# Edge attention scores in the GNN phase moved from the vector engine to the tensor engine, through PSUM transposes

A Trainium2 kernel in raw Bass, reviewed for correctness before it was run.

## The reference

~~~python
import numpy as np
import jax
import jax.numpy as jnp
def _softmax(x, axis=-1):
    return jax.nn.softmax(x, axis=axis)
def _gelu(x):
    return jax.nn.gelu(x, approximate=True)
def _silu(x):
    return jax.nn.silu(x)
def _sigmoid(x):
    return jax.nn.sigmoid(x)
def _layernorm(x, axis=-1, eps=1e-05):
    m = jnp.mean(x, axis=axis, keepdims=True)
    v = jnp.var(x, axis=axis, keepdims=True)
    return (x - m) / jnp.sqrt(v + eps)
def _scatter_add(tgt, idx, src, axis=0):
    return tgt.at[idx].add(src)
def _segment_sum(src, seg, n):
    return jax.ops.segment_sum(src, seg, n)
kernel_name = 'mk_gnn_ffn_d1_gnn_r8_cc42c7'
def setup_inputs(seed: int=0):
    np.random.seed(seed)
    _w = jnp.asarray
    def _rec_inputs():
        import jax
        import jax.numpy as jnp
        _gk = jax.random.key(seed)
        x = -0.0003713 + 1 * jax.random.normal(jax.random.fold_in(_gk, 1), (6250, 256), jnp.float32)
        src = jax.random.randint(jax.random.fold_in(_gk, 2), (100000,), 0, 6250, jnp.int32)
        dst = jax.random.randint(jax.random.fold_in(_gk, 3), (100000,), 0, 6250, jnp.int32)
        _o = jnp.argsort(dst, stable=True)
        src = src[_o]
        dst = dst[_o]
        return (x, src, dst)
    x, src, dst = _rec_inputs()
    def _L0_gnn_setup():
        import jax, jax.numpy as jnp
        import numpy as np
        N_NODES = 6250
        N_EDGES = 100000
        IN_FEATS = 256
        OUT_FEATS = 256
        NUM_HEADS = 8
        FEATS_PER_HEAD = OUT_FEATS // NUM_HEADS
        LN_EPS = 1e-05
        key = jax.random.key(seed)
        ks = jax.random.split(key, 8)
        glorot = lambda k, shp: jax.random.normal(k, shp, jnp.float32) * np.sqrt(2.0 / (shp[0] + shp[-1]))
        return {'feat': jax.random.normal(ks[0], (N_NODES, IN_FEATS), jnp.float32), 'Wsrc': glorot(ks[1], (OUT_FEATS, IN_FEATS)), 'bsrc': jnp.zeros((OUT_FEATS,), jnp.float32), 'Wdst': glorot(ks[2], (OUT_FEATS, IN_FEATS)), 'bdst': jnp.zeros((OUT_FEATS,), jnp.float32), 'Wval': glorot(ks[3], (OUT_FEATS, IN_FEATS)), 'bval': jnp.zeros((OUT_FEATS,), jnp.float32), 'attn': glorot(ks[4], (1, NUM_HEADS, FEATS_PER_HEAD)), 'src': jax.random.randint(ks[5], (N_EDGES,), 0, N_NODES, jnp.int32), 'dst': jax.random.randint(ks[6], (N_EDGES,), 0, N_NODES, jnp.int32)}
    _L0_gnn_all = _L0_gnn_setup()
    _L0_gnn_in = {k: v for k, v in _L0_gnn_all.items() if k in ('Wsrc', 'bsrc', 'Wdst', 'bdst', 'Wval', 'bval', 'attn')}
    del _L0_gnn_all
    def _L0_ffn_setup():
        import jax, jax.numpy as jnp
        import numpy as np
        B, S, H, F, E, K = (8, 512, 256, 512, 16, 2)
        EPS = 1e-05
        key = jax.random.key(seed)
        ks = jax.random.split(key, 9)
        sc = 0.02
        return {'x': jax.random.normal(ks[0], (B, S, H), dtype=jnp.float32), 'gate_w': jax.random.normal(ks[1], (H, E), dtype=jnp.float32) * sc, 'gate_b': jnp.zeros((E,), dtype=jnp.float32), 'w1': jax.random.normal(ks[2], (E, H, F), dtype=jnp.float32) * sc, 'b1': jnp.zeros((E, F), dtype=jnp.float32), 'w2': jax.random.normal(ks[3], (E, F, H), dtype=jnp.float32) * sc, 'b2': jnp.zeros((E, H), dtype=jnp.float32), 'gamma': jnp.ones((H,), dtype=jnp.float32), 'beta': jnp.zeros((H,), dtype=jnp.float32)}
    _L0_ffn_all = _L0_ffn_setup()
    _L0_ffn_in = {k: v for k, v in _L0_ffn_all.items() if k in ('gate_w', 'gate_b', 'w1', 'b1', 'w2', 'b2', 'gamma', 'beta')}
    del _L0_ffn_all
    return {'x': x, 'src': src, 'dst': dst, 'L0_gnn_Wsrc': _L0_gnn_in['Wsrc'], 'L0_gnn_bsrc': _L0_gnn_in['bsrc'], 'L0_gnn_Wdst': _L0_gnn_in['Wdst'], 'L0_gnn_bdst': _L0_gnn_in['bdst'], 'L0_gnn_Wval': _L0_gnn_in['Wval'], 'L0_gnn_bval': _L0_gnn_in['bval'], 'L0_gnn_attn': _L0_gnn_in['attn'], 'L0_ffn_gate_w': _L0_ffn_in['gate_w'], 'L0_ffn_gate_b': _L0_ffn_in['gate_b'], 'L0_ffn_w1': _L0_ffn_in['w1'], 'L0_ffn_b1': _L0_ffn_in['b1'], 'L0_ffn_w2': _L0_ffn_in['w2'], 'L0_ffn_b2': _L0_ffn_in['b2'], 'L0_ffn_gamma': _L0_ffn_in['gamma'], 'L0_ffn_beta': _L0_ffn_in['beta']}
def reference(x, src, dst, L0_gnn_Wsrc, L0_gnn_bsrc, L0_gnn_Wdst, L0_gnn_bdst, L0_gnn_Wval, L0_gnn_bval, L0_gnn_attn, L0_ffn_gate_w, L0_ffn_gate_b, L0_ffn_w1, L0_ffn_b1, L0_ffn_w2, L0_ffn_b2, L0_ffn_gamma, L0_ffn_beta):
    import jax
    import jax.numpy as jnp
    def _L0_gnn_ref(feat, Wsrc, bsrc, Wdst, bdst, Wval, bval, attn, src, dst):
        import jax, jax.numpy as jnp
        import numpy as np
        N_NODES = 6250
        N_EDGES = 100000
        IN_FEATS = 256
        OUT_FEATS = 256
        NUM_HEADS = 8
        FEATS_PER_HEAD = OUT_FEATS // NUM_HEADS
        LN_EPS = 1e-05
        N = feat.shape[0]
        mu = jnp.mean(feat, axis=-1, keepdims=True)
        var = jnp.var(feat, axis=-1, keepdims=True)
        h = (feat - mu) / jnp.sqrt(var + LN_EPS)
        feat_src = (h @ Wsrc.T + bsrc).reshape(N, NUM_HEADS, FEATS_PER_HEAD)
        feat_dst = (h @ Wdst.T + bdst).reshape(N, NUM_HEADS, FEATS_PER_HEAD)
        feat_val = (h @ Wval.T + bval).reshape(N, NUM_HEADS, FEATS_PER_HEAD)
        e = jax.nn.silu(feat_src[src] + feat_dst[dst])
        score = jnp.einsum('ehf,xhf->eh', e, attn)
        smax = jax.ops.segment_max(score, dst, num_segments=N)
        a = jnp.exp(score - smax[dst])
        denom = jax.ops.segment_sum(a, dst, num_segments=N)
        a = a / denom[dst]
        msg = feat_val[src] * a[:, :, None]
        h_upd = jax.ops.segment_sum(msg, dst, num_segments=N)
        h_upd = h_upd.reshape(N, OUT_FEATS)
        h_upd = h_upd + h
        return jax.nn.silu(h_upd)
    def _L0_ffn_ref(x, gate_w, gate_b, w1, b1, w2, b2, gamma, beta):
        import jax, jax.numpy as jnp
        import numpy as np
        B, S, H, F, E, K = (8, 512, 256, 512, 16, 2)
        EPS = 1e-05
        gate_logits = x @ gate_w + gate_b
        topk_vals, topk_idx = jax.lax.top_k(gate_logits, K)
        topk_w = jax.nn.softmax(topk_vals, axis=-1)
        h = jax.nn.relu(jnp.einsum('bsh,ehf->bsef', x, w1) + b1)
        expert_out = jnp.einsum('bsef,efh->bseh', h, w2) + b2
        sel = jnp.take_along_axis(expert_out, topk_idx[:, :, :, None], axis=2)
        moe = jnp.sum(topk_w[..., None] * sel, axis=2)
        y = x + moe
        mu = jnp.mean(y, axis=-1, keepdims=True)
        var = jnp.var(y, axis=-1, keepdims=True)
        return (y - mu) / jnp.sqrt(var + EPS) * gamma + beta
    x = x + _L0_gnn_ref(_layernorm(x, axis=-1), L0_gnn_Wsrc, L0_gnn_bsrc, L0_gnn_Wdst, L0_gnn_bdst, L0_gnn_Wval, L0_gnn_bval, L0_gnn_attn, src, dst)
    x = x + _L0_ffn_ref(_layernorm(x, axis=-1)[None], L0_ffn_gate_w, L0_ffn_gate_b, L0_ffn_w1, L0_ffn_b1, L0_ffn_w2, L0_ffn_b2, L0_ffn_gamma, L0_ffn_beta)[0]
    return x
_drawn_inputs = setup_inputs
def setup_inputs(seed=0):
    import zlib
    import numpy as np
    out = dict(_drawn_inputs(seed))
    spreads = {'L0_gnn_bsrc': (0.0, 0.8),
     'L0_gnn_bdst': (0.0, 0.8),
     'L0_gnn_bval': (0.0, 0.1),
     'L0_ffn_gate_b': (0.0, 0.294),
     'L0_ffn_b1': (0.0, 0.8),
     'L0_ffn_b2': (0.0, 0.278),
     'L0_ffn_gamma': (1.0, 0.2),
     'L0_ffn_beta': (0.0, 0.1)}
    factors = {}
    for name, (base, spread) in spreads.items():
        noise = np.random.default_rng([zlib.crc32(name.encode()), seed]).standard_normal(out[name].shape)
        drawn = base * np.exp(spread * noise) if base else spread * noise
        out[name] = jnp.asarray(drawn.astype(out[name].dtype))
    for name, factor in factors.items():
        out[name] = (out[name] * factor).astype(out[name].dtype)
    return out
~~~

## The kernel before

This version passed the check below.

Parts that the change does not touch are left out, as marked.

~~~python
from contextlib import ExitStack
import concourse.bass as bass
from concourse import mybir
F32 = mybir.dt.float32
BF16 = mybir.dt.bfloat16
I32 = mybir.dt.int32
U32 = mybir.dt.uint32
ALU = mybir.AluOpType
ACT = mybir.ActivationFunctionType
AX = mybir.AxisListType
P = 128
BIG = 1e38
EPS = 1e-5
def build_gnn_moe(nc, x, src, dst, Wsrc, bsrc, Wdst, bdst, Wval, bval, attn,
                  gate_w, gate_b, w1, b1, w2, b2, gamma, beta, out):
    N, D = x.shape
    E = src.shape[0]
    H = attn.shape[1]
    FH = D // H
    NE, _, F = w1.shape
    KB = D // P
    FB = F // P
    NT = -(-N // P)
    LAST = N - (NT - 1) * P
    J = 7
    COLS = -(-E // (P * 2 * J)) * 2 * J
    GROUPS = COLS // J
    REC = D + 2 * H
    ACC = D + H
    M1 = J + 1
    TB = 7
    NBATCH = NT // TB
    S2 = 2 * NT
    MT = 2 * (-(-(2 * NT * P + NE * (P - 1)) // (2 * P)))
    assert NT == TB * NBATCH and (NT - 3) % 2 == 0 and COLS % (2 * J) == 0 and D == 256 and F == 512
    with ExitStack() as ctx:
        def sb(name, shape, dt=F32):
            return ctx.enter_context(nc.sbuf_tensor(name, shape, dt))
        def sem(name):
            return ctx.enter_context(nc.semaphore(name))
        def dram(name, shape, dt=F32):
            return nc.dram_tensor(name, shape, dt, kind="Internal").ap()
# ... lines 43 to 56 left out
        idx_dst = [sb(f"idx_dst{b}", [P, J], I32) for b in range(2)]
        sv = [sb(f"sv{b}", [P, J, 2 * D]) for b in range(2)]
        fd = [sb(f"fd{b}", [P, J, D]) for b in range(2)]
        th = sb("th", [P, J, D])
        msg = sb("msg", [P, J, ACC])
        rec = [sb(f"rec{b}", [P, J, REC]) for b in range(2)]
        carry = sb("carry", [P, ACC])
        hot_low = [sb(f"hot_low{b}", [P, J, P], BF16) for b in range(2)]
        hot_high = [sb(f"hot_high{b}", [P, J, NT], BF16) for b in range(2)]
        seg_mask = sb("seg_mask", [P, H * M1 + 1])
        score = sb("score", [P, H, M1])
        fmax = sb("fmax", [P, H * M1])
        smax = sb("smax", [P, H, M1])
        diff = sb("diff", [P, H, M1])
        wgt = sb("wgt", [P, H, M1])
        ident = sb("ident", [P, P])
        iota_p = sb("iota_p", [P, 1])
        iota_f = sb("iota_f", [P, P])
        iota_bf = sb("iota_bf", [P, P], BF16)
        attn_half = sb("attn_half", [P, D])
        stats = sb("stats", [P, NT, 6])
        mv = sb("mv", [P, NT, 2])
        rstd = sb("rstd", [P, NT])
        sd = sb("sd", [P, NT])
        ones_bf = sb("ones_bf", [P, P], BF16)
        before_bf = sb("before_bf", [P, P], BF16)
        upper = sb("upper", [P, P])
        ones = sb("ones", [P, P])
        head_of = sb("head_of", [H, D])
        prev_dst = sb("prev_dst", [P, 1], I32)
        chain = sb("chain", [P, 1])
        nflag = sb("nflag", [P, 8, NT])
        idx_last = sb("idx_last", [P, NT], I32)
        idx_tail = sb("idx_tail", [P, NT], I32)
        top_w = sb("top_w", [P, 2, NT])
        slot = sb("slot", [P, S2], I32)
        tile_expert = sb("tile_expert", [P, MT], I32)
        b1_of = sb("b1_of", [P, FB, MT])
        epsc = sb("epsc", [P, 1])
        bank = [ctx.enter_context(nc.psum_tensor(f"bank{k}", [P, 512], F32)) for k in range(8)]
        sv0f = sv[0][:, :, :].rearrange("p a b -> p (a b)")
        sv1f = sv[1][:, :, :].rearrange("p a b -> p (a b)")
        thf = th[:, :, :].rearrange("p a b -> p (a b)")
        wT = sv0f[:, 0:KB * 3 * D].rearrange("p (k o) -> p k o", k=KB)
        w_raw = sv0f[:, KB * 3 * D:2 * KB * 3 * D].rearrange("p (m k) -> p m k", k=D)
        bias3 = sv1f[:, 2048:2048 + 3 * D]
        stage = [sv1f[:, 768 * b:768 * b + 768] for b in range(2)]
        hT = [sv1f[:, 1536 + 256 * b:1792 + 256 * b].rearrange("p (k c) -> p k c", k=KB) for b in range(2)]
        h_row = [sv1f[:, 2816 + 256 * b:3072 + 256 * b] for b in range(2)]
        tailT = fd[0][:, :, :].rearrange("p a b -> p (a b)")
        aT = tailT[:, 0:KB * P].rearrange("p (k l) -> p k l", k=KB)
        mT = tailT[0:H, 256:384]
        dT = tailT[0:H, 384:512]
# ... lines 110 to 114 left out
        chain_wide = tailT[:, 1280:1408]
        accT = fd[1][:, 0, :].rearrange("p (k l) -> p k l", k=KB)
        tail_sb = msg[:, :, :].rearrange("p a b -> p (a b)")[:, 0:REC]
        no_tail = msg[:, :, :].rearrange("p a b -> p (a b)")[0:1, REC:2 * REC]
        node_rec = [sv0f[:, 0:TB * REC].rearrange("p (a b) -> p a b", a=TB),
                    sv1f[:, 0:TB * REC].rearrange("p (a b) -> p a b", a=TB)]
        node_car = rec
        u_sb = fd[0]
        moves = sv0f[:, 1904:2016].rearrange("p (a b) -> p a b", a=TB)
        moved = sv0f[:, 2016:2128].rearrange("p (a b) -> p a b", a=TB)
        nmax = sv0f[:, 2128:2184].rearrange("p (a b) -> p a b", a=TB)
        nden = sv0f[:, 2184:2240].rearrange("p (a b) -> p a b", a=TB)
        flat = lambda t: t[:, :, :].rearrange("p a b -> p (a b)")
        fd0f, fd1f, msgf, rec0f, rec1f = flat(fd[0]), flat(fd[1]), flat(msg), flat(rec[0]), flat(rec[1])
        W = NE * S2
        chosen = fd0f[:, 0:W].rearrange("p (e s) -> p e s", e=NE)
# ... lines 131 to 234 left out
        out_gathered = [sem(f"out_gathered{b}") for b in range(2)]
        got_used = sem("got_used")
        share_turned = sem("share_turned")
        share_kept = sem("share_kept")
        b2_ready = sem("b2_ready")
        y_var = sem("y_var")
        y_sd = sem("y_sd")
        out_ready = sem("out_ready")
        out_stored = [sem(f"out_stored{b}") for b in range(2)]
        p2 = sem("p2_vector_done")
        gathers_issued = sem("gathers_issued")
        gathered = [sem(f"gathered{b}") for b in range(2)]
        z_ready = sem("z_ready")
        tanh_ready = sem("tanh_ready")
        diff_ready = sem("diff_ready")
        wgt_ready = sem("wgt_ready")
        side_ready = sem("side_ready")
        msg_used = sem("msg_used")
        rec_ready = sem("rec_ready")
        rec_stored = [sem(f"rec_stored{b}") for b in range(2)]
        hot_ready = sem("hot_ready")
        hot_used = sem("hot_used")
        def node_tiles(eng, step):
            for t in range(3):
                step(t, t % 2, t >= 2)
            with eng.Fori(0, (NT - 3) // 2) as i:
                for k in range(2):
                    step(i * 2 + (3 + k), (3 + k) % 2, True)
        def expert_tiles(eng, step):
            for i in range(2):
                step(i, i, False, False)
            with eng.Fori(1, MT // 2 - 1) as p:
                for b in range(2):
                    step(p * 2 + b, b, True, False)
            for i in (MT - 2, MT - 1):
                step(i, i % 2, True, i == MT - 1)
        def edge_groups(eng, step):
            for b in range(2):
                step(0, b, True)
            with eng.Fori(1, GROUPS // 2) as i:
                for b in range(2):
                    step(i, b, False)
        @block.sync
        def _(sp):
            sp.wait_ge(x_padded, 1)
            for c in range(8):
                sp.dma_start(node_x[:, 6 * c:6 * c + 6, :],
                             x[768 * c:768 * c + 768, :].rearrange("(t p) d -> p t d", p=P)).then_inc(x_loaded, 16)
            sp.dma_start(node_x[0:LAST, NT - 1, :], x[(NT - 1) * P:N, :]).then_inc(x_loaded, 16)
            for m, W in enumerate((Wsrc, Wval, Wdst)):
                sp.dma_start(w_raw[:, 2 * m:2 * m + 2, :],
                             W.rearrange("(o p) k -> p o k", p=P)).then_inc(consts_loaded, 16)
            for m, bb in enumerate((bsrc, bval, bdst)):
                sp.dma_start(bias3[:, m * D:(m + 1) * D],
                             bb.rearrange("(a d) -> a d", a=1).to_broadcast([P, D])).then_inc(consts_loaded, 16)
            sp.dma_start(attn_half[:, :], attn.rearrange("a h f -> a (h f)").to_broadcast([P, D])).then_inc(consts_loaded, 16)
            sp.wait_ge(prev_set, 1)
            sp.dma_start(prev_dst[1:P, :], dst[0:(P - 1) * COLS].rearrange("(p j) -> p j", j=COLS)[:, COLS - 1:COLS],
                         allow_slow_non_contiguous=True).then_inc(prev_loaded, 16)
            sp.wait_ge(edges_padded, 2)
            full = E // COLS
            for arr, t in ((src, src_all), (dst, dst_all)):
                for a, z in ((0, 112), (112, full)):
                    sp.dma_start(t[a:z, 0:COLS], arr[a * COLS:z * COLS].rearrange("(p j) -> p j", j=COLS)).then_inc(edges_loaded, 16)
                sp.dma_start(t[full:full + 1, 0:E - full * COLS],
                             arr[full * COLS:E].rearrange("(p j) -> p j", p=1)).then_inc(edges_loaded, 16)
            sp.wait_ge(zeros_made, 1)
            zw = MT * D // 19
            sp.dma_start(expert_in.rearrange("(p r) d -> p (r d)", p=P).rearrange("p (a b) -> p a b", b=zw),
                         thf[:, 0:zw].unsqueeze(1).to_broadcast([P, 19, zw])).then_inc(zeros_stored, 16)
            def store_tile(t, s, again):
                sp.wait_ge(stage_ready, t + 1)
# ... lines 307 to 309 left out
            rv = records.rearrange("(p j) r -> p j r", p=P)
            def store_group(i, b, first):
                sp.wait_ge(side_ready, i * 2 + (b + 1))
                sp.wait_ge(rec_ready, i * 2 + (b + 1))
# ... lines 314 to 321 left out
            sp.dma_start(gate_w_sb, gate_w.rearrange("(k p) e -> p k e", p=P)).then_inc(ffn_loaded, 16)
            sp.dma_start(gate_b_sb, gate_b.rearrange("(a e) -> a e", a=1).to_broadcast([P, NE])).then_inc(ffn_loaded, 16)
            sp.dma_start(gamma_sb, gamma.rearrange("(a e) -> a e", a=1).to_broadcast([P, D])).then_inc(ffn_loaded, 16)
            sp.dma_start(beta_sb, beta.rearrange("(a e) -> a e", a=1).to_broadcast([P, D])).then_inc(ffn_loaded, 16)
            sp.dma_start(b1_sb, b1).then_inc(ffn_loaded, 16)
            sp.dma_start(b2_sb, b2).then_inc(ffn_loaded, 16)
# ... lines 328 to 337 left out
            def load_expert(i, b, again, last):
# ... lines 339 to 341 left out
                if again:
                    sp.wait_ge(hidden, i - 1)
                sp.dma_start(w1_sb[b].unsqueeze(1), w1[bass.ds(e, 1), :, :].rearrange("a (k p) f -> p a k f", p=P)).then_inc(w1_loaded[b], 16)
                if again:
                    sp.wait_ge(expert_done, i - 1)
                sp.dma_start(w2_sb[b].unsqueeze(1), w2[bass.ds(e, 1), :, :].rearrange("a (k p) f -> p a k f", p=P)).then_inc(w2_loaded[b], 16)
                if again:
                    store_eout(i - 2, b)
# ... lines 350 to 362 left out
        def _(pool):
            pool.memset(node_x[:, NT - 1, :], 0.0).then_inc(x_padded, 1)
            pool.memset(src_all[:, COLS - 352:], 0).then_inc(edges_padded, 1)
            pool.memset(dst_all[:, COLS - 352:], N).then_inc(edges_padded, 1)
            pool.memset(thf, 0.0).then_inc(zeros_made, 1)
            pool.memset(ident[:, :], 0.0).then_inc(consts_made, 1)
            pool.iota(iota_f[:, :], pattern=[[1, P]], base=0, channel_multiplier=0,
                      allow_small_or_imprecise_dtypes=True).then_inc(consts_made, 1)
            pool.iota(iota_p[:, :], pattern=[[1, 1]], base=0, channel_multiplier=1,
                      allow_small_or_imprecise_dtypes=True).then_inc(consts_made, 1)
            pool.memset(epsc[:, :], EPS).then_inc(consts_made, 1)
            pool.memset(upper[:, :], 1.0).then_inc(consts_made, 1)
            pool.memset(ones[:, :], 1.0).then_inc(consts_made, 1)
            pool.memset(head_of[:, :], 1.0).then_inc(consts_made, 1)
            pool.memset(prev_dst[:, :], -1).then_inc(prev_set, 1)
            pool.wait_ge(consts_made, 7)
            pool.affine_select(out=upper[:, :], in_=upper[:, :], compare_op=ALU.is_ge, fill=0.0,
                               base=0, pattern=[[1, P]], channel_multiplier=-1).then_inc(consts_made, 1)
            pool.affine_select(out=head_of[:, :], in_=head_of[:, :], compare_op=ALU.is_ge, fill=0.0,
                               base=0, pattern=[[1, D]], channel_multiplier=-FH).then_inc(consts_made, 1)
            pool.wait_ge(consts_made, 9)
            pool.affine_select(out=head_of[:, :], in_=head_of[:, :], compare_op=ALU.is_ge, fill=0.0,
                               base=FH - 1, pattern=[[-1, D]], channel_multiplier=FH).then_inc(consts_made, 1)
            pool.affine_select(out=ident[:, :], in_=ident[:, :], compare_op=ALU.not_equal, fill=1.0,
                               base=0, pattern=[[-1, P]], channel_multiplier=1).then_inc(consts_made, 1)
            pool.wait_ge(stage_stored[0], 16 * 2 * ((NT + 1) // 2))
            pool.wait_ge(stage_stored[1], 16 * 2 * (NT // 2))
            def gather_group(i, b, first):
                pool.wait_ge(idx_ready, i * 2 + (b + 1))
                pool.sem_inc(gathers_issued, 1)
                for j in range(J):
                    pool.indirect_dma_start(sv[b][:, j, :], None, sv_table,
                                            bass.IndirectOffsetOnAxis(idx_src[b][:, j:j + 1], 0)).then_inc(gathered[b], 16)
                    pool.indirect_dma_start(fd[b][:, j, :], None, d_table,
                                            bass.IndirectOffsetOnAxis(idx_dst[b][:, j:j + 1], 0)).then_inc(gathered[b], 16)
            edge_groups(pool, gather_group)
            pool.wait_ge(node_idx_ready, 2)
# ... lines 400 to 402 left out
            for c in range(NBATCH):
# ... lines 404 to 406 left out
                for k in range(TB):
                    t = c * TB + k
                    pool.indirect_dma_start(node_rec[b][:, k, :], None, records,
                                            bass.IndirectOffsetOnAxis(idx_last[:, t:t + 1], 0)).then_inc(node_gathered[b], 16)
                    pool.indirect_dma_start(node_car[b][:, k, :], None, lane_tails,
                                            bass.IndirectOffsetOnAxis(idx_tail[:, t:t + 1], 0)).then_inc(node_gathered[b], 16)
            pool.wait_ge(slot_ready, 1)
            pool.wait_ge(zeros_stored, 16)
            for s in range(S2):
                pool.indirect_dma_start(expert_in, bass.IndirectOffsetOnAxis(slot[:, s:s + 1], 0),
                                        node_h[:, s % NT, :], None).then_inc(tokens_sent, 16)
            for b in range(2):
                pool.wait_ge(eout_stored[b], 16 * (MT // 2))
            for c in range(NBATCH):
# ... lines 421 to 423 left out
                for k in range(TB):
                    for h in range(2):
                        s = h * NT + c * TB + k
                        pool.indirect_dma_start(got[b][h][:, k, :], None, expert_out,
                                                bass.IndirectOffsetOnAxis(slot[:, s:s + 1], 0)).then_inc(out_gathered[b], 16)
        @block.tensor
        def _(pe):
            pe.wait_ge(consts_made, 11)
            pe.wait_ge(consts_loaded, 16 * 7)
            for m in range(3):
                for k in range(KB):
                    for o in range(2):
                        ins = pe.transpose(bank[2 * m + k][:, o * P:(o + 1) * P],
                                           w_raw[:, 2 * m + o, k * P:(k + 1) * P], ident[:, :])
                    ins.then_inc(w_turned, 1)
            pe.wait_ge(w_kept, 6)
            def project(t, s, again):
                if again:
                    pe.wait_ge(hT_ready, t - 1)
                pe.wait_ge(row_ready, t + 1)
                for k in range(KB):
                    ins = pe.transpose(bank[s][:, k * P:(k + 1) * P], h_row[s][:, k * P:(k + 1) * P], ident[:, :])
                ins.then_inc(h_turned, 1)
                pe.wait_ge(hT_ready, t + 1)
                if again:
                    pe.wait_ge(stage_ready, t - 1)
                for k in range(KB):
                    pe.matmul(bank[2 + 2 * s][:, :], hT[s][:, k, :], wT[:, k, 0:2 * D], start=(k == 0), stop=(k == KB - 1))
                for k in range(KB):
                    ins = pe.matmul(bank[3 + 2 * s][:, 0:D], hT[s][:, k, :], wT[:, k, 2 * D:3 * D],
                                    start=(k == 0), stop=(k == KB - 1))
                ins.then_inc(projected, 1)
            node_tiles(pe, project)
            def count_group(i, b, first):
                pe.wait_ge(hot_ready, i * 2 + (b + 1))
                for j in range(J):
                    ins = pe.matmul(bank[6][:, 0:NT], hot_low[b][:, j, :], hot_high[b][:, j, :],
                                    start=(first and b == 0 and j == 0), stop=False, skip_group_check=True)
                ins.then_inc(hot_used, 1)
            edge_groups(pe, count_group)
            pe.wait_ge(degrees_kept, 1)
            pe.matmul(bank[7][:, 0:NT], upper[:, :], nflag[:, 0, :], start=True, stop=True)
            pe.matmul(bank[7][:, 64:64 + NT], ones[:, :], nflag[:, 0, :], start=True, stop=True).then_inc(degrees_summed, 1)
            pe.wait_ge(rec_ready, GROUPS)
            pe.wait_ge(side_ready, GROUPS)
            pe.wait_ge(chain_ready, 1)
            tail = rec[1][:, J - 1, :]
            pe.transpose(bank[0][0:H, 0:P], tail[:, ACC:REC], ident[:, :])
            pe.transpose(bank[0][0:H, P:2 * P], tail[:, D:ACC], ident[:, :])
            pe.transpose(bank[0][:, 2 * P:3 * P], chain_wide, ident[:, :])
            for k in range(KB):
                ins = pe.transpose(bank[1][:, k * P:(k + 1) * P], tail[:, k * P:(k + 1) * P], ident[:, :])
            ins.then_inc(tails_turned, 1)
            pe.wait_ge(lane_factors, 1)
            for k in range(KB):
                ins = pe.matmul(bank[2 + k][:, 0:2 * P], head_of[:, k * P:(k + 1) * P], lane_exp, start=True, stop=True)
            ins.then_inc(factors_wide, 1)
            pe.wait_ge(lanes_summed, 1)
            for k in range(KB):
                pe.transpose(bank[4][:, k * P:(k + 1) * P], accT[:, k, :], ident[:, :])
            pe.transpose(bank[4][:, D:D + H], lane_den, ident[0:H, 0:H])
            pe.transpose(bank[4][:, ACC:REC], lane_max, ident[0:H, 0:H]).then_inc(tails_back, 1)
            pe.wait_ge(ffn_loaded, 16 * 6)
            def gate(t, s, again):
                if again:
                    pe.wait_ge(yT_ready, t - 1)
                pe.wait_ge(y_row, t + 1)
                for k in range(KB):
                    ins = pe.transpose(bank[s][:, k * P:(k + 1) * P], h_row[s][:, k * P:(k + 1) * P], ident[:, :])
                ins.then_inc(y_turned, 1)
                pe.wait_ge(yT_ready, t + 1)
# ... lines 495 to 549 left out
            PREV_AGAIN = [False]
# ... lines 551 to 555 left out
            with pe.Fori(2, MT // 2 - 1) as p:
                for b in range(2):
                    expert_step(p * 2 + b, b, True, False)
            expert_step(MT - 2, 0, True, False)
            expert_step(MT - 1, 1, True, True)
            second_layer(MT - 1, 1, True)
            for t in range(NT):
                s = t % 2
                if t >= 2:
                    pe.wait_ge(share_kept, t - 1)
                pe.transpose(bank[s][0:NE, 0:P], share[:, t, :], ident[:, :]).then_inc(share_turned, 1)
                pe.wait_ge(share_kept, t + 1)
                if t >= 2:
                    pe.wait_ge(got_used, t - 1)
                pe.matmul(bank[2 + s][:, 0:D], share_t[:, s, :], b2_sb, start=True, stop=True).then_inc(b2_ready, 1)
        @block.scalar
        def _(act):
# ... lines 573 to 579 left out
            def keep_hT(t, s, again):
                if again:
                    act.wait_ge(h_turned, t - 1)
                act.wait_ge(h_normed, t + 1)
                act.copy(h_row[s], node_h[:, t, :]).then_inc(row_ready, 1)
                if again:
                    act.wait_ge(projected, t - 1)
                act.wait_ge(h_turned, t + 1)
                act.copy(hT[s].rearrange("p k c -> p (k c)"), bank[s][:, 0:2 * P]).then_inc(hT_ready, 1)
            node_tiles(act, keep_hT)
            def edge_group(i, b, first):
                act.wait_ge(z_ready, i * 2 + (b + 1))
                act.activation(th[:, :, :], fd[b][:, :, :], ACT.Tanh, scale=0.5).then_inc(tanh_ready, 1)
                if not first:
                    act.wait_ge(rec_stored[b], i * 16)
                act.wait_ge(diff_ready, i * 2 + (b + 1))
                act.activation(wgt[:, :, :], diff[:, :, :], ACT.Exp).then_inc(wgt_ready, 1)
                act.copy(rec[b][:, :, ACC:REC].rearrange("p j h -> p h j"), smax[:, :, 1:M1]).then_inc(side_ready, 1)
            edge_groups(act, edge_group)
            act.wait_ge(lane_moves, 1)
            act.activation(lane_exp, lane_exp, ACT.Exp).then_inc(lane_moved, 1)
            for c in range(NBATCH):
                act.wait_ge(moves_ready, c + 1)
                act.activation(moved, moves, ACT.Exp).then_inc(moved_ready, 1)
                act.wait_ge(u_ready, c + 1)
                act.activation(th[:, :, :], u_sb[:, :, :], ACT.Tanh, scale=0.5).then_inc(u_tanh, 1)
            act.wait_ge(var_ready, 3)
            act.activation(sd[:, :], mv[:, :, 1], ACT.Sqrt, bias=epsc[:, 0:1]).then_inc(sd_ready, 1)
# ... lines 608 to 620 left out
            def keep_tokT(i, b, again):
# ... lines 622 to 624 left out
                act.copy(tokT[b].rearrange("p k c -> p (k c)"), bank[b][:, 0:2 * P]).then_inc(tokT_ready, 1)
            keep_tokT(0, 0, False)
            def act_step(i, b, again, last):
                if not last:
# ... lines 629 to 649 left out
        def _(dve):
            n0 = [0]
            def link(ins):
                n0[0] += 1
                ins.then_inc(p0, 1)
                dve.wait_ge(p0, n0[0])
            dve.wait_ge(x_loaded, 16 * 9)
            def tile_stats(v, i):
                for k in range(TB):
                    ins = dve.bn_stats(stats[:, i * TB + k, :], v[:, i * TB + k, :])
                link(ins)
                for k in range(TB):
                    ins = dve.bn_aggr(mv[:, i * TB + k, :], stats[:, i * TB + k, :])
# ... lines 663 to 666 left out
            dve.wait_ge(sd_ready, 1)
            link(dve.reciprocal(rstd[:, :], sd[:, :]))
            for i in range(NBATCH):
                for t in range(i * TB, (i + 1) * TB):
                    ins = dve.tensor_scalar(node_h[:, t, :], node_x[:, t, :], mv[:, t, 0:1], rstd[:, t:t + 1],
                                            ALU.subtract, ALU.mult)
                link(ins)
                ins = tile_stats(node_h, i)
            ins.then_inc(var_ready, 1)
            dve.wait_ge(sd_ready, 2)
            link(dve.reciprocal(rstd[:, :], sd[:, :]))
            with dve.Fori(0, NT) as t:
                dve.tensor_scalar(node_h[:, t, :], node_h[:, t, :], mv[:, t, 0:1], rstd[:, bass.ds(t, 1)],
                                  ALU.subtract, ALU.mult).then_inc(h_normed, 1)
            dve.wait_ge(edges_loaded, 16 * 6)
            dve.wait_ge(zeros_stored, 16)
            link(dve.memset(same[:, 0:1], 0.0))
            link(dve.tensor_tensor(same[:, 1:COLS], dst_all[:, 1:COLS], dst_all[:, 0:COLS - 1], ALU.is_equal))
            low_i = thf[:, 0:COLS].bitcast(I32)
            link(dve.tensor_single_scalar(low_i, dst_all[:, 0:COLS], P - 1, op=ALU.bitwise_and))
            link(dve.tensor_copy(dst_low[:, :], low_i))
            link(dve.tensor_single_scalar(low_i, dst_all[:, 0:COLS], 7, op=ALU.arith_shift_right))
            link(dve.tensor_copy(dst_high[:, :], low_i))
            dve.wait_ge(consts_made, 11)
            link(dve.tensor_copy(iota_bf[:, :], iota_f[:, :]))
            dve.wait_ge(consts_loaded, 16 * 7)
            link(dve.tensor_scalar(attn_half[:, :], attn_half[:, :], 0.5, None, ALU.mult))
            link(dve.memset(seg_mask[:, :], -BIG))
            link(dve.memset(smax[:, :, :], 0.0))
            link(dve.memset(rec[1][:, :, :], 0.0))
            dve.wait_ge(prev_loaded, 16)
            dve.tensor_tensor(nflag[:, 1, 0:1], dst_all[:, 0:1], prev_dst[:, :], ALU.is_equal)
            link(dve.tensor_reduce(nflag[:, 2, 0:1], same[:, 1:COLS], AX.X, ALU.min))
            link(dve.tensor_tensor(chain[:, :], nflag[:, 1, 0:1], nflag[:, 2, 0:1], ALU.mult))
            def add_bias(t, s, again):
                dve.wait_ge(projected, t + 1)
                if again:
                    dve.wait_ge(stage_stored[s], half(t) * 32)
                dve.tensor_tensor(stage[s][:, 0:2 * D], bank[2 + 2 * s][:, :], bias3[:, 0:2 * D], ALU.add)
# ... lines 706 to 708 left out
                half = lambda t: t // 2
                add_bias(t, t % 2, t >= 2)
            with dve.Fori(0, (NT - 3) // 2) as i:
                for k in range(2):
                    half = lambda t: i + (3 + k) // 2
                    add_bias(i * 2 + (3 + k), (3 + k) % 2, True)
            dve.wait_ge(stage_stored[0], 16 * 2 * ((NT + 1) // 2))
            dve.wait_ge(stage_stored[1], 16 * 2 * (NT // 2))
            for b in range(2):
                link(dve.tensor_copy(idx_src[b][:, :], src_all[:, b * J:(b + 1) * J]))
                dve.tensor_copy(idx_dst[b][:, :], dst_all[:, b * J:(b + 1) * J]).then_inc(idx_ready, 1)
            dve.wait_ge(idx_ready, 2)
            STEPS = 13 + J - 1
            def edge_group(i, b, first):
                g1 = i * 2 + (b + 1)
                col = i * (2 * J) + b * J
                n = [0]
                def mark(ins):
                    n[0] += 1
                    ins.then_inc(e0, 1)
                def done():
                    dve.wait_ge(e0, i * (2 * STEPS) + (b * STEPS + n[0]))
                dve.wait_ge(gathered[b], i * (16 * 2 * J) + 16 * 2 * J)
                dve.tensor_tensor(fd[b][:, :, :], fd[b][:, :, :], sv[b][:, :, 0:D], ALU.add).then_inc(z_ready, 1)
                mark(dve.tensor_scalar(seg_mask[:, 0:H * M1].rearrange("p (h j) -> p h j", h=H)[:, :, 1:M1],
                                       same[:, bass.ds(col, J)].unsqueeze(1).to_broadcast([P, H, J]),
                                       BIG, -BIG, ALU.mult, ALU.add))
                mark(dve.tensor_copy(score[:, :, 0:1], smax[:, :, J:M1]))
                if not first:
                    dve.wait_ge(hot_used, g1 - 2)
                mark(dve.tensor_tensor(hot_high[b][:, :, :],
                                       iota_bf[:, 0:NT].unsqueeze(1).to_broadcast([P, J, NT]),
                                       dst_high[:, bass.ds(col, J)].unsqueeze(2).to_broadcast([P, J, NT]), ALU.is_equal))
                dve.tensor_tensor(hot_low[b][:, :, :],
                                  iota_bf[:, :].unsqueeze(1).to_broadcast([P, J, P]),
                                  dst_low[:, bass.ds(col, J)].unsqueeze(2).to_broadcast([P, J, P]),
                                  ALU.is_equal).then_inc(hot_ready, 1)
                dve.wait_ge(z_ready, g1)
                mark(dve.tensor_tensor(sv[b][:, :, 0:D], fd[b][:, :, :],
                                       attn_half[:, :].unsqueeze(1).to_broadcast([P, J, D]), ALU.mult))
                done()
                dve.wait_ge(tanh_ready, g1)
                mark(dve.scalar_tensor_tensor(out=th[:, :, :], in0=th[:, :, :], scalar=1.0, in1=sv[b][:, :, 0:D],
                                              op0=ALU.add, op1=ALU.mult))
                done()
                mark(dve.tensor_reduce(score[:, :, 1:M1].rearrange("p h j -> p j h"),
                                       th[:, :, :].rearrange("p j (h f) -> p j h f", h=H), AX.X, ALU.add))
                done()
                mark(dve.tensor_tensor_scan(fmax[:, :], seg_mask[:, 0:H * M1],
                                            score[:, :, :].rearrange("p h j -> p (h j)"), 0.0, ALU.add, ALU.max))
                done()
                if not first or b:
                    dve.wait_ge(side_ready, g1 - 1)
                mark(dve.tensor_tensor_scan(smax[:, :, :].rearrange("p h j -> p (h j)")[:, ::-1],
                                            seg_mask[:, 1:H * M1 + 1][:, ::-1],
                                            fmax[:, ::-1], 0.0, ALU.add, ALU.max))
                done()
                dve.tensor_tensor(diff[:, :, :], score[:, :, :], smax[:, :, :], ALU.subtract).then_inc(diff_ready, 1)
                dve.wait_ge(wgt_ready, g1)
                mark(dve.tensor_tensor(msg[:, :, 0:D].rearrange("p j (h f) -> p j h f", h=H),
                                       sv[b][:, :, D:2 * D].rearrange("p j (h f) -> p j h f", h=H),
                                       wgt[:, :, 1:M1].rearrange("p h j -> p j h").unsqueeze(3).to_broadcast([P, J, H, FH]),
                                       ALU.mult))
                mark(dve.tensor_copy(msg[:, :, D:ACC], wgt[:, :, 1:M1].rearrange("p h j -> p j h")))
                mark(dve.tensor_tensor(carry[:, 0:D].rearrange("p (h f) -> p h f", h=H),
                                       rec[1 - b][:, J - 1, 0:D].rearrange("p (h f) -> p h f", h=H),
                                       wgt[:, :, 0:1].to_broadcast([P, H, FH]), ALU.mult))
                mark(dve.tensor_tensor(carry[:, D:ACC], rec[1 - b][:, J - 1, D:ACC],
                                       wgt[:, :, 0], ALU.mult))
                done()
                mark(dve.tensor_copy(idx_src[b][:, :], src_all[:, bass.ds(col + 2 * J, J)] if not first else
                                     src_all[:, (b + 2) * J:(b + 3) * J]))
                done()
                dve.tensor_copy(idx_dst[b][:, :], dst_all[:, bass.ds(col + 2 * J, J)] if not first else
                                dst_all[:, (b + 2) * J:(b + 3) * J]).then_inc(idx_ready, 1)
                if not first:
                    dve.wait_ge(rec_stored[b], i * 16)
                for j in range(J):
# ... lines 787 to 793 left out
                    else:
                        ins.then_inc(rec_ready, 1)
                        dve.wait_ge(rec_ready, g1)
                assert n[0] == STEPS, n[0]
            edge_groups(dve, edge_group)
# ... lines 799 to 836 left out
            link1(dve.tensor_tensor(lane_exp[:, P + 1:2 * P], lane_max[:, 0:P - 1], lane_max[:, 1:P], ALU.subtract))
            dve.tensor_scalar(lane_exp[:, P:2 * P], lane_exp[:, P:2 * P], 0.0, None, ALU.min).then_inc(lane_moves, 1)
            dve.wait_ge(lane_moved, 1)
            dve.tensor_tensor(lane_exp[:, P:2 * P], lane_exp[:, P:2 * P], chainT[0:H, :], ALU.mult).then_inc(lane_factors, 1)
# ... lines 841 to 855 left out
            for c in range(NBATCH):
                b = c % 2
                R, C = node_rec[b], node_car[b]
# ... lines 859 to 967 left out
            link2(dve.tensor_copy(tile_expert[:, :], tile_of))
            dve.tensor_scalar(e_hot, tile_of[0:NE, :], iota_p[0:NE, 0:1], None, ALU.is_equal).then_inc(e_hot_ready, 1)
            c3 = fd1f[:, 0:NT * NE].rearrange("p (e t) -> p e t", e=NE)
            c4 = fd1f[:, NT * NE:2 * NT * NE].rearrange("p (e t) -> p e t", e=NE)
# ... lines 972 to 1012 left out
_NAMES = {"x": "x", "src": "src", "dst": "dst", "Wsrc": "L0_gnn_Wsrc", "bsrc": "L0_gnn_bsrc", "Wdst": "L0_gnn_Wdst",
# ... lines 1014 to 1016 left out
def kernel(**inputs):
# ... lines 1018 to 1022 left out
    for short, name in _NAMES.items():
        a = _np.ascontiguousarray(inputs[name])
        arrays[f"in_{short}"] = a
        args[short] = nc.dram_tensor(f"in_{short}", a.shape, mybir.dt.from_np(a.dtype), kind="ExternalInput").ap()
    shape = inputs["x"].shape
    out = nc.dram_tensor("out_0", shape, F32, kind="ExternalOutput").ap()
# ... lines 1029 to 1032 left out
~~~

## The change

The edge loop formed `feat_src + feat_dst`, the silu product and the per-head reduction on the vector engine. The new version adds the two gathered rows by accumulating two fp32 transposes in PSUM and takes tanh and silu on the feature-major result. It then contracts with a block-masked attention matrix `attn_head` on the tensor engine, so the scores come back with edges on partitions. This should remove three large passes from the vector engine in each group.

~~~diff
--- before.py
+++ after.py
@@ -72,9 +72,10 @@
         ident = sb("ident", [P, P])
         iota_p = sb("iota_p", [P, 1])
         iota_f = sb("iota_f", [P, P])
         iota_bf = sb("iota_bf", [P, P], BF16)
-        attn_half = sb("attn_half", [P, D])
+        attn_col = sb("attn_col", [P, KB])
+        attn_head = sb("attn_head", [P, KB, H])
         stats = sb("stats", [P, NT, 6])
         mv = sb("mv", [P, NT, 2])
         rstd = sb("rstd", [P, NT])
         sd = sb("sd", [P, NT])
@@ -92,9 +93,12 @@
         slot = sb("slot", [P, S2], I32)
         tile_expert = sb("tile_expert", [P, MT], I32)
         b1_of = sb("b1_of", [P, FB, MT])
         epsc = sb("epsc", [P, 1])
-        bank = [ctx.enter_context(nc.psum_tensor(f"bank{k}", [P, 512], F32)) for k in range(8)]
+        psum = ctx.enter_context(nc.psum_tensor("psum", [P, 8 * 512], F32))
+        bank = [psum[:, 512 * k:512 * (k + 1)] for k in range(8)]
+        zT = psum[:, 0:J * KB * P]
+        zT4 = zT.rearrange("p (j k e) -> p j k e", j=J, k=KB)
         sv0f = sv[0][:, :, :].rearrange("p a b -> p (a b)")
         sv1f = sv[1][:, :, :].rearrange("p a b -> p (a b)")
         thf = th[:, :, :].rearrange("p a b -> p (a b)")
         wT = sv0f[:, 0:KB * 3 * D].rearrange("p (k o) -> p k o", k=KB)
@@ -243,9 +247,12 @@
         out_stored = [sem(f"out_stored{b}") for b in range(2)]
         p2 = sem("p2_vector_done")
         gathers_issued = sem("gathers_issued")
         gathered = [sem(f"gathered{b}") for b in range(2)]
+        attn_masked = sem("attn_masked")
         z_ready = sem("z_ready")
+        silu_ready = sem("silu_ready")
+        scored = sem("scored")
         tanh_ready = sem("tanh_ready")
         diff_ready = sem("diff_ready")
         wgt_ready = sem("wgt_ready")
         side_ready = sem("side_ready")
@@ -286,9 +293,10 @@
                              W.rearrange("(o p) k -> p o k", p=P)).then_inc(consts_loaded, 16)
             for m, bb in enumerate((bsrc, bval, bdst)):
                 sp.dma_start(bias3[:, m * D:(m + 1) * D],
                              bb.rearrange("(a d) -> a d", a=1).to_broadcast([P, D])).then_inc(consts_loaded, 16)
-            sp.dma_start(attn_half[:, :], attn.rearrange("a h f -> a (h f)").to_broadcast([P, D])).then_inc(consts_loaded, 16)
+            sp.dma_start(attn_col[:, :], attn.rearrange("a h f -> (a h f)").rearrange("(k p) -> p k", p=P),
+                         allow_slow_non_contiguous=True).then_inc(consts_loaded, 16)
             sp.wait_ge(prev_set, 1)
             sp.dma_start(prev_dst[1:P, :], dst[0:(P - 1) * COLS].rearrange("(p j) -> p j", j=COLS)[:, COLS - 1:COLS],
                          allow_slow_non_contiguous=True).then_inc(prev_loaded, 16)
             sp.wait_ge(edges_padded, 2)
@@ -373,8 +381,15 @@
             pool.memset(epsc[:, :], EPS).then_inc(consts_made, 1)
             pool.memset(upper[:, :], 1.0).then_inc(consts_made, 1)
             pool.memset(ones[:, :], 1.0).then_inc(consts_made, 1)
             pool.memset(head_of[:, :], 1.0).then_inc(consts_made, 1)
+            pool.memset(attn_head[:, :, :], 0.5).then_inc(attn_masked, 1)
+            pool.wait_ge(attn_masked, 1)
+            pool.affine_select(out=attn_head[:, :, :], in_=attn_head[:, :, :], compare_op=ALU.is_ge, fill=0.0,
+                               base=0, pattern=[[P, KB], [-FH, H]], channel_multiplier=1).then_inc(attn_masked, 1)
+            pool.wait_ge(attn_masked, 2)
+            pool.affine_select(out=attn_head[:, :, :], in_=attn_head[:, :, :], compare_op=ALU.is_ge, fill=0.0,
+                               base=FH - 1, pattern=[[-P, KB], [FH, H]], channel_multiplier=-1).then_inc(attn_masked, 1)
             pool.memset(prev_dst[:, :], -1).then_inc(prev_set, 1)
             pool.wait_ge(consts_made, 7)
             pool.affine_select(out=upper[:, :], in_=upper[:, :], compare_op=ALU.is_ge, fill=0.0,
                                base=0, pattern=[[1, P]], channel_multiplier=-1).then_inc(consts_made, 1)
@@ -454,8 +469,24 @@
                                     start=(k == 0), stop=(k == KB - 1))
                 ins.then_inc(projected, 1)
             node_tiles(pe, project)
             def count_group(i, b, first):
+                if not first or b:
+                    pe.wait_ge(silu_ready, i * 2 + b)
+                pe.wait_ge(gathered[b], i * (16 * 2 * J) + 16 * 2 * J)
+                for j in range(J):
+                    for k in range(KB):
+                        pe.matmul(zT4[:, j, k, :], sv[b][:, j, k * P:(k + 1) * P], ident[:, :],
+                                  is_transpose=True, start=True, stop=False)
+                        ins = pe.matmul(zT4[:, j, k, :], fd[b][:, j, k * P:(k + 1) * P], ident[:, :],
+                                        is_transpose=True, start=False, stop=True)
+                ins.then_inc(z_ready, 1)
+                pe.wait_ge(silu_ready, i * 2 + (b + 1))
+                for j in range(J):
+                    for k in range(KB):
+                        ins = pe.matmul(bank[4][:, j * H:(j + 1) * H], thf[:, (j * KB + k) * P:(j * KB + k + 1) * P],
+                                        attn_head[:, k, :], start=(k == 0), stop=(k == KB - 1))
+                ins.then_inc(scored, 1)
                 pe.wait_ge(hot_ready, i * 2 + (b + 1))
                 for j in range(J):
                     ins = pe.matmul(bank[6][:, 0:NT], hot_low[b][:, j, :], hot_high[b][:, j, :],
                                     start=(first and b == 0 and j == 0), stop=False, skip_group_check=True)
@@ -588,9 +619,11 @@
                 act.copy(hT[s].rearrange("p k c -> p (k c)"), bank[s][:, 0:2 * P]).then_inc(hT_ready, 1)
             node_tiles(act, keep_hT)
             def edge_group(i, b, first):
                 act.wait_ge(z_ready, i * 2 + (b + 1))
-                act.activation(th[:, :, :], fd[b][:, :, :], ACT.Tanh, scale=0.5).then_inc(tanh_ready, 1)
+                if not first or b:
+                    act.wait_ge(scored, i * 2 + b)
+                act.activation(thf, zT, ACT.Tanh, scale=0.5).then_inc(tanh_ready, 1)
                 if not first:
                     act.wait_ge(rec_stored[b], i * 16)
                 act.wait_ge(diff_ready, i * 2 + (b + 1))
                 act.activation(wgt[:, :, :], diff[:, :, :], ACT.Exp).then_inc(wgt_ready, 1)
@@ -689,9 +722,11 @@
             link(dve.tensor_copy(dst_high[:, :], low_i))
             dve.wait_ge(consts_made, 11)
             link(dve.tensor_copy(iota_bf[:, :], iota_f[:, :]))
             dve.wait_ge(consts_loaded, 16 * 7)
-            link(dve.tensor_scalar(attn_half[:, :], attn_half[:, :], 0.5, None, ALU.mult))
+            dve.wait_ge(attn_masked, 3)
+            link(dve.tensor_tensor(attn_head[:, :, :], attn_head[:, :, :],
+                                   attn_col[:, :].unsqueeze(2).to_broadcast([P, KB, H]), ALU.mult))
             link(dve.memset(seg_mask[:, :], -BIG))
             link(dve.memset(smax[:, :, :], 0.0))
             link(dve.memset(rec[1][:, :, :], 0.0))
             dve.wait_ge(prev_loaded, 16)
@@ -717,9 +752,9 @@
             for b in range(2):
                 link(dve.tensor_copy(idx_src[b][:, :], src_all[:, b * J:(b + 1) * J]))
                 dve.tensor_copy(idx_dst[b][:, :], dst_all[:, b * J:(b + 1) * J]).then_inc(idx_ready, 1)
             dve.wait_ge(idx_ready, 2)
-            STEPS = 13 + J - 1
+            STEPS = 11 + J - 1
             def edge_group(i, b, first):
                 g1 = i * 2 + (b + 1)
                 col = i * (2 * J) + b * J
                 n = [0]
@@ -727,10 +762,8 @@
                     n[0] += 1
                     ins.then_inc(e0, 1)
                 def done():
                     dve.wait_ge(e0, i * (2 * STEPS) + (b * STEPS + n[0]))
-                dve.wait_ge(gathered[b], i * (16 * 2 * J) + 16 * 2 * J)
-                dve.tensor_tensor(fd[b][:, :, :], fd[b][:, :, :], sv[b][:, :, 0:D], ALU.add).then_inc(z_ready, 1)
                 mark(dve.tensor_scalar(seg_mask[:, 0:H * M1].rearrange("p (h j) -> p h j", h=H)[:, :, 1:M1],
                                        same[:, bass.ds(col, J)].unsqueeze(1).to_broadcast([P, H, J]),
                                        BIG, -BIG, ALU.mult, ALU.add))
                 mark(dve.tensor_copy(score[:, :, 0:1], smax[:, :, J:M1]))
@@ -742,18 +775,14 @@
                 dve.tensor_tensor(hot_low[b][:, :, :],
                                   iota_bf[:, :].unsqueeze(1).to_broadcast([P, J, P]),
                                   dst_low[:, bass.ds(col, J)].unsqueeze(2).to_broadcast([P, J, P]),
                                   ALU.is_equal).then_inc(hot_ready, 1)
-                dve.wait_ge(z_ready, g1)
-                mark(dve.tensor_tensor(sv[b][:, :, 0:D], fd[b][:, :, :],
-                                       attn_half[:, :].unsqueeze(1).to_broadcast([P, J, D]), ALU.mult))
-                done()
                 dve.wait_ge(tanh_ready, g1)
-                mark(dve.scalar_tensor_tensor(out=th[:, :, :], in0=th[:, :, :], scalar=1.0, in1=sv[b][:, :, 0:D],
-                                              op0=ALU.add, op1=ALU.mult))
-                done()
-                mark(dve.tensor_reduce(score[:, :, 1:M1].rearrange("p h j -> p j h"),
-                                       th[:, :, :].rearrange("p j (h f) -> p j h f", h=H), AX.X, ALU.add))
+                dve.scalar_tensor_tensor(out=thf, in0=thf, scalar=1.0, in1=zT,
+                                         op0=ALU.add, op1=ALU.mult).then_inc(silu_ready, 1)
+                dve.wait_ge(scored, g1)
+                mark(dve.tensor_copy(score[:, :, 1:M1].rearrange("p h j -> p j h"),
+                                     bank[4][:, 0:J * H].rearrange("p (j h) -> p j h", h=H)))
                 done()
                 mark(dve.tensor_tensor_scan(fmax[:, :], seg_mask[:, 0:H * M1],
                                             score[:, :, :].rearrange("p h j -> p (h j)"), 0.0, ALU.add, ALU.max))
                 done()
~~~

## The check

The check is the build for the chip, then a run in the instruction-level simulator with its race detector on. The run must end, and the outputs must be finite and agree with the reference within bounds. The ways it can end:

A. it passes
B. a data race: two accesses to the same memory (SBUF, PSUM or DRAM) that nothing orders, a PSUM bank conflict among them
C. a semaphore race: a wait that different increments can meet, or an increment or clear that is not ordered with a wait and can change what the wait sees
D. deadlock or hang: instructions wait on each other for ever, whether the build finds the cycle, the simulator stops, or the run times out
E. NaN or inf turns up in an output or on the way
F. wrong values: finite, but they differ from the reference by more than the check allows
G. a read of memory that was never written or still holds another tile's data, or an access out of bounds
H. the build refuses the kernel: no space, an operand or instruction that the hardware rules do not allow, or a check of the builder such as low-precision accumulation
I. the chip stops the program with an error

## The review, before the run

**PSUM layout.** `zT` covers 7·2·128 = 1792 fp32 columns, which is banks 0–2 and half of bank 3. Scores use columns 0–55 of bank 4, and counts stay in bank 6. Each 128-column transpose output lies inside one bank. ACT and DVE read across bank boundaries, which the single `psum` tensor makes contiguous. The Trainium skill's "Advanced Engine Details and Errata" allows one instruction to read several banks.

**Accumulation bits.** Each `(j, k)` pair runs `start=True`, then `start=False`, back to back. A later start in the same bank clears only the bits of finished sums. The score pairs over `k` are sequential too. Bank 6 is not hit by another group's start in the edge loop.

**Least trusted place.** `is_transpose=True, start=False` must add rather than overwrite. The skill's "PSUM — Partial Sum Buffer" limits the never-accumulates rule to 1- and 2-byte transposes, and says an fp32 transpose sets the written bits. Data, identity and output are all fp32 here, so the add should happen. A builder rule against an open transpose group, or a simulator that overwrites, is the remaining risk.

**`zT` reuse.** For 0-based group g, PE waits `silu_ready` ≥ g before the transposes. The DVE silu of g−1, the last reader of `zT`, is then done, and ACT's tanh precedes it through `tanh_ready`.

**`thf` reuse.** ACT waits `scored` ≥ g before writing tanh of group g, so PE has finished reading group g−1. DVE rewrites `thf` in place after `tanh_ready`, and PE reads it after `silu_ready` ≥ g+1. The earlier zero store and `low_i` use are ordered through `zeros_stored`, `link`, `idx_ready` and `gathered`.

**Bank 4.** PE writes scores of g+1 only after silu of g+1. DVE issues that silu after `done()` on the score copy of g. PE may be writing bank 6 or banks 0–3 during the copy, never bank 4.

**Earlier and later PSUM users.** Projection reads of banks 0–5 finish before `stage_stored` and `hT_ready`, and the first gather waits on `stage_stored`. The tail transposes wait for `rec_ready` and `side_ready` at GROUPS.

**Gather buffers.** DVE no longer waits on `gathered[b]`. Its read of `sv[b][:, :, D:2 * D]` and its rewrite of `idx_src[b]` still follow the chain `gathered` → PE → `z_ready` → ACT → `tanh_ready`/`wgt_ready`. The next gather waits `idx_ready`, which follows both the PE reads and the `msg` read.

**Counts.** Marks per group fall from 13 to 11 before the J−1 loop, because the multiply and the STT lost theirs and the copy replaced the reduce. `STEPS = 11 + J - 1` = 17 agrees. `consts_loaded` stays at 7 DMAs. `attn_masked` reaches 3.

**Deadlock.** PE's wait for silu of g needs DVE to pass `hot_used` ≥ g−1, met by counts of g−2, which PE issued earlier. `hot_ready` comes before the DVE tanh wait. Gathers for g need `idx_ready` from DVE at g−2. No cycle over the 112 groups.

**Layout and mask.** Partition p of block k is feature 128k+p, matching `attn_col[p, k]`. The two selects keep 0 ≤ 128k+p−32h ≤ 31, which is the right head. The matmul yields `[edge, h]`, matching the `(j h)` view in the copy.

**Numerics.** 0.5·z·(1+tanh(z/2)) is silu, with the half carried in `attn_head`. Everything stays fp32, so only rounding order changes. A top-2 tie could flip, but that is unlikely.

**Operands and uninitialised reads.** The STT has one PSUM input. All of `zT` and the 56 score columns are written before use. `bank[k]` is now a slice, and further slicing works. The strided `attn_col` load carries `allow_slow_non_contiguous=True`.

Chances: A 0.70, B 0.05, C 0.02, D 0.03, E 0.01, F 0.07, G 0.02, H 0.09, I 0.01.

Forecast: A

## The result

The version passed the check.

## Which parts matter

Each of these was run through the same check:

- the change without its part at lines 458 to 592 (from `pe.wait_ge(hot_ready, i * 2 + (b + 1))`) of the kernel before: deadlocked ("DeadlockException: Deadlock detected! / simulate(): machine quiescent with 37 timeline(s) still parked — deadlock: /   core 0 I-131: parked on SemWait { wait: SyncWait { sync_type: semaphore, id: 203, ant_name: Some("side_ready"), wait_mode: sem_ge_imm, wait_value: Some(1), wait_reg: None }, receive_overhead_ns: 0 }")

## Why

**What the one partial run settles.** The run without the part at lines 458 to 592 undid both the PE transposes and score matmuls and the new ACT tanh. The DVE add that used to carry `.then_inc(z_ready, 1)` stayed deleted, so nothing in the printed code incremented `z_ready` or `scored`.

In code order, ACT waits `act.wait_ge(z_ready, i * 2 + (b + 1))` before its tanh, exp and the copy that increments `side_ready`. SP opens each store with `sp.wait_ge(side_ready, i * 2 + (b + 1))`. The reported park on `side_ready` with value 1 fits SP's first store, held by ACT, which is held at `z_ready`. The message prints only that one parked wait, so the rest of the chain is read from the code. In the printed code of the new version PE is the only producer of `z_ready`.

**Accumulating the transposes.** `sv` goes in with `start=True`, and `fd` follows at once with `start=False` on the same 128 columns. No other `start=True` in that bank comes between them. On a chip, by the PSUM page's rules, had all `sv` transposes been issued first, later starts would have cleared the bits of earlier columns in the same bank, and the adds there would have become overwrites. Bank 6 holds the only group that stays open across trips. Scores use bank 4 and `zT` uses banks 0 to 3, so no new start reaches it. A score tile in bank 6 would have damaged the degree counts. These slips were not run.

**Order on `zT` and `thf`.** The chain is PE `z_ready`, ACT `tanh_ready`, DVE `silu_ready`, PE `scored`. The wait that carries most is `pe.wait_ge(silu_ready, i * 2 + (b + 1))` before the score matmuls. It keeps PE from reading `thf` before the product is there.

The same wait also protects `zT` on the next trip. With g counted from 0, trip g ends its wait at g+1, and the wait at the top of trip g+1 asks for g+1 again. The top wait therefore repeats what PE already knows. ACT's `scored` wait is nearly covered too: the next `z_ready` comes from transposes issued after the score matmuls, and the Trainium skill's "PSUM — Partial Sum Buffer" says matmuls complete in program order. Whether the race detector would accept the kernel without either wait was not run.

**Bank 4.** DVE copies scores after `dve.wait_ge(scored, g1)`, and `done()` follows. PE rewrites bank 4 only after the next `silu_ready`, which DVE issues later. During the copy PE can be in bank 6 or banks 0 to 3, so the two engines do not meet in a bank.

**Gathered rows and indices.** DVE dropped its own `gathered[b]` wait. It still reads the value half of `sv[b]` and rewrites `idx_src[b]`. Both come after `tanh_ready`, which follows ACT's `z_ready` wait, which follows PE's `pe.wait_ge(gathered[b], i * (16 * 2 * J) + 16 * 2 * J)`. That wait is for 224 per trip, which is 14 DMAs of 16. Issuing the index copy before the tanh wait would have opened a race with the gathers.

**Counts.** Eleven marks before the J−1 loop match `STEPS = 11 + J - 1`, and `assert n[0] == STEPS, n[0]` would stop a wrong count at build. `attn_masked` gets one memset and two selects, which is 3. `consts_loaded` still gets seven DMAs.

**Numbers.** `attn_head` keeps 0 ≤ 128k + p − 32h ≤ 31, the features of head h. Its 0.5 carries the half in z·(1 + tanh(z/2))/2. A wrong sign in a select would have kept the wrong features for a head.

**Not settled.** No run isolates the accumulation, the mask, or any single wait. Their roles rest on reading, plus the pass of the whole.

## On a chip

The pass indicates that the simulator adds the second fp32 transpose onto the first. The PSUM page cited above says an fp32 transpose sets the written bits and confines the never-accumulates rule to 1- and 2-byte elements, but it reports no measured sum of two fp32 transposes, so that add on a chip is open. Speed on the chip rests on nothing shown.

## The review in hindsight

The forecast was right. The deciding step was naming `is_transpose=True, start=False` as the place to trust least and arguing it from the dtype, with the builder and the simulator left as the remaining risk: "Data, identity and output are all fp32 here, so the add should happen." The other decisive step was following the dropped DVE wait through "`gathered` → PE → `z_ready` → ACT → `tanh_ready`/`wgt_ready`". That showed the gather buffers and indices were still ordered.

The counts were worked with real numbers, and the 11 marks plus 6 agree with the assert.

There is one omission without effect on the answer. For `zT` reuse the review credits the wait at the top of `count_group`. The previous trip's `pe.wait_ge(silu_ready, i * 2 + (b + 1))` already gives the same value on the same engine.

## What to carry to other kernels

When a producer moves to another engine, check that its semaphore is still incremented, and only where meant, and that every engine that lost a direct wait is still ordered through the new chain; here, undoing the PE and ACT parts while the DVE add stayed deleted deadlocked the run. When sums are built in PSUM with start flags, keep each sum's matmuls adjacent within a bank and keep long-open sums in a bank where no other start falls, because a start clears the written bits of the whole bank in the quadrants it writes. Before relying on a transpose to accumulate, check its element size: 1- and 2-byte transposes never do, and for fp32 no measured sum on a chip is shown here.
